# A change to a kernel

A Trainium2 kernel in Tile for eight cores. Each change is traced through the code before it is run; then its result is given, and at the end why.

## The inputs

From the reference program:

~~~python
kernel_name = 'mk_decoder_postln_d1_seqx_r8_0bf160'
~~~

The reference program's inputs, by name, type and shape, before any split over the cores:

~~~text
x: bfloat16 [8, 128, 512]
ctx_4096: bfloat16 [8, 128, 512]
mask_1x1xSxS2_ff0: bfloat16 [1, 1, 128, 128]
L0_xattn_q_proj_w: bfloat16 [4096, 512]
L0_xattn_k_proj_w: bfloat16 [1024, 512]
L0_xattn_v_proj_w: bfloat16 [1024, 512]
L0_xattn_o_proj_w: bfloat16 [512, 4096]
L0_xattn_q_norm_w: bfloat16 [128]
L0_xattn_k_norm_w: bfloat16 [128]
L0_ffn_gate_w: bfloat16 [513, 3]
L0_ffn_gate_b: bfloat16 [3]
L0_ffn_w1: bfloat16 [3, 512, 512]
L0_ffn_b1: bfloat16 [3, 512]
L0_ffn_w2: bfloat16 [3, 512, 512]
L0_ffn_b2: bfloat16 [3, 512]
~~~

## The kernel

This version passes the check below.

~~~python
import numpy as np
import ml_dtypes
import concourse.bass as bass
from concourse import mybir
from concourse.kernels.custom_comms.mesh import (
    tile_mesh_allgather_device,
    tile_mesh_alltoall_device,
)
AX = ("core_a", "core_b", "hbm")
GROUPS = [list(range(8))]
ACT = mybir.ActivationFunctionType
ALU = mybir.AluOpType
X = mybir.AxisListType.X
BF = mybir.dt.bfloat16
F32 = mybir.dt.float32
def input_shard_spec():
    return {
        "x": (None, None, AX),
        "ctx_4096": (AX, None, None),
        "L0_xattn_q_proj_w": (AX, None),
        "L0_xattn_k_proj_w": (AX, None),
        "L0_xattn_v_proj_w": (AX, None),
        "L0_xattn_o_proj_w": (None, AX),
    }
def _constants():
    i = np.arange(128)
    eye = np.eye(128)
    block = np.where((i[:, None] % 16) == (i[None, :] % 16), 0.0, -1e30)
    cb = np.concatenate([eye, 2 * eye, block], axis=1).astype(ml_dtypes.bfloat16)
    ones = np.ones((128, 128))
    row0 = np.zeros((128, 128))
    row0[0] = 1
    vis = int(128 * 0.3)
    tv = np.zeros((128, 2))
    tv[vis:, 0] = 1.0 / ((128 - vis) * 512)
    tv[:vis, 1] = 1.0 / (vis * 512)
    cf = np.concatenate([ones, row0, tv], axis=1).astype(np.float32)
    return cb, cf
def kernel(tc, ins, outs):
    nc = tc.nc
    cb_np, cf_np = _constants()
    cb_dram = nc.inline_tensor(cb_np, name="consts_bf16")
    cf_dram = nc.inline_tensor(cf_np, name="consts_f32")
    x, ctx = ins["x"], ins["ctx_4096"]
    out = outs[0]
    with (
        tc.sbuf_pool(name="once", bufs=1) as pool,
        tc.sbuf_pool(name="work", bufs=3) as work,
        tc.psum_pool(name="ps", bufs=1) as ps,
        tc.manual_schedule(
            engines={
                mybir.EngineType.PE, mybir.EngineType.Activation, mybir.EngineType.DVE, mybir.EngineType.SP,
            }
        ),
    ):
        def after(inst, point):
            tc.add_manual_dep(
                inst.ins, point.ins.name,
                mybir.DependencyInfo(mybir.DependencyClass.Sync, mybir.DependencyReason.DATA),
                reason="spread the loads",
            )
        def pst(name, tag):
            bufs = {"q": 2, "s": 2, "o": 1, "x": 1, "m": 1}[tag]
            return ps.tile([128, 512], F32, name=name, tag=tag, bufs=bufs)
        tbank = ps.tile([128, 2, 512], BF, name="tbank")
        turn = [0]
        def bft(name, tag):
            if tag == "t":
                turn[0] ^= 1
                return tbank[:, turn[0], :]
            bufs = {"q": 2, "s": 2, "o": 1, "x": 1, "m": 1}[tag]
            return ps.tile([128, 1024], BF, name=name, tag=tag, bufs=bufs)
        chain = [None]
        def pl(inst):
            if chain[0] is not None:
                tc.add_manual_dep(
                    inst.ins, chain[0].name,
                    mybir.DependencyInfo(mybir.DependencyClass.NoSync, mybir.DependencyReason.DATA),
                    reason="Pool order",
                )
            chain[0] = inst.ins
            return inst
        def send(kind, dst, src, stream):
            def go():
                if kind == "gather":
                    tile_mesh_allgather_device(
                        tc, dst, src, "R p f -> S p R f", replica_groups=GROUPS, stream=stream
                    )
                else:
                    tile_mesh_alltoall_device(tc, dst, src, replica_groups=GROUPS, stream=stream)
            if chain[0] is None:
                go()
            else:
                with tc.issue_after(chain[0]):
                    go()
            for ins in reversed(nc.cur_bb.bb.instructions):
                if isinstance(ins, mybir.InstRemoteDMABroadcastHostgenTriggerAnt):
                    chain[0] = ins
                    break
        cb = pool.tile([128, 384], BF, name="cb")
        xs = pool.tile([128, 8, 64], BF, name="xs")
        cx = pool.tile([128, 512], BF, name="cx")
        wk = pool.tile([128, 512], BF, name="wk")
        wv = pool.tile([128, 512], BF, name="wv")
        wq = pool.tile([128, 4, 512], BF, name="wq")
        wo = pool.tile([128, 4, 512], BF, name="wo")
        cf = pool.tile([128, 258], F32, name="cf")
        msk = pool.tile([128, 128], BF, name="msk")
        w1 = pool.tile([128, 3, 4, 512], BF, name="w1")
        w2 = pool.tile([128, 3, 4, 512], BF, name="w2")
        nw = pool.tile([128, 2], BF, name="nw")
        b1 = pool.tile([128, 3, 4], BF, name="b1")
        b2 = pool.tile([1, 3 * 512], BF, name="b2")
        gw = pool.tile([128, 4, 3], BF, name="gw")
        gl = pool.tile([1, 6], BF, name="gl")
        nc.sync.dma_start(out=xs[:], in_=x.rearrange("b c l -> c b l"))
        nc.scalar.dma_start(out=cb[:], in_=cb_dram[:, :])
        nc.sync.dma_start(out=cx[:], in_=ctx[0])
        nc.scalar.dma_start(out=wk[:], in_=ins["L0_xattn_k_proj_w"][:, :])
        nc.sync.dma_start(out=wv[:], in_=ins["L0_xattn_v_proj_w"][:, :])
        nc.sync.dma_start(
            out=wq[:], in_=ins["L0_xattn_q_proj_w"].rearrange("(h d) i -> d h i", h=4)
        )
        nc.sync.dma_start(out=nw[:, 0:1], in_=ins["L0_xattn_q_norm_w"][:].unsqueeze(1))
        nc.sync.dma_start(out=nw[:, 1:2], in_=ins["L0_xattn_k_norm_w"][:].unsqueeze(1))
        nc.sync.dma_start(out=msk[:], in_=ins["mask_1x1xSxS2_ff0"][0, 0])
        def load(dst, src_ap, point):
            after(nc.sync.dma_start(out=dst, in_=src_ap), point)
        ident, ident2, block = cb[:, 0:128], cb[:, 128:256], cb[:, 256:384]
        ones_f, row0_f, tv = cf[:, 0:128], cf[:, 128:256], cf[:, 256:258]
        mhalf = pool.tile([128, 8], F32, name="mhalf")
        nc.vector.memset(mhalf[:], -0.5)
        base_e = pool.tile([128, 3], F32, name="base_e")
        nc.vector.memset(base_e[:], float(np.e))
        epst = pool.tile([128, 1], F32, name="epst")
        nc.vector.memset(epst[:], 1e-5)
        ones_row = pool.tile([1, 128], BF, name="ones_row")
        nc.vector.memset(ones_row[:], 1.0)
        ones_col = pool.tile([128, 1], BF, name="ones_col")
        nc.vector.memset(ones_col[:], 1.0)
        nc.scalar.preload_act_table_set("natural_log_exp_and_others")
        xr = pool.tile([128, 4, 8, 16], BF, name="xr")
        nc.vector.tensor_copy(xr[:], xs[:].rearrange("c n (g l) -> c g n l", g=4))
        xrf = xr[:].rearrange("c g n l -> c g (n l)")
        def xg(g):
            return xrf[:, g, :]
        def transposes(src, name, tag):
            t = bft(name, tag)
            for k in range(4):
                nc.tensor.transpose(t[:, 128 * k : 128 * (k + 1)], src(k), ident)
            return t[:, 0:512].rearrange("p (k d) -> p k d", k=4)
        sm = pool.tile([128, 4, 128], F32, name="sm")
        nmx = pool.tile([128, 4], F32, name="nmx")
        p1 = pool.tile([128, 4, 128], BF, name="p1")
        sum1 = pool.tile([128, 4], F32, name="sum1")
        r1 = pool.tile([128, 4], F32, name="r1")
        pn1 = pool.tile([128, 4, 128], BF, name="pn1")
        pt1 = pool.tile([128, 512], BF, name="pt1")
        xt = pool.tile([128, 4, 128], BF, name="xt")
        ysend = pool.tile([128, 8, 64], BF, name="ysend")
        grs = []
        for hf in range(2):
            gr = pst(f"gr{hf}", "s")
            for g in (0, 1):
                nc.tensor.matmul(
                    gr[:, 128 * g : 128 * (g + 1)], xg(2 * hf + g), xg(2 * hf + g), start=True, stop=True
                )
            grs.append(gr)
        cxt = pool.tile([128, 4, 128], BF, name="cxt")
        cx_ps = transposes(lambda k: cx[:, 128 * k : 128 * (k + 1)], "cx_ps", "o")
        nc.scalar.copy(cxt[:], cx_ps)
        cxa = pool.tile([128, 8, 512], BF, name="cxa")
        send("gather", cxa[:], cxt[:].rearrange("p k t -> p (k t)"), "ctx")
        cxa_v = cxa[:].rearrange("p r (k t) -> p r k t", k=4)
        xt_ps = transposes(xg, "xt_ps", "t")
        for hf in range(2):
            hs = slice(2 * hf, 2 * hf + 2)
            nc.vector.scalar_tensor_tensor(
                sm[:, hs, :], grs[hf][:, 0:256].rearrange("p (g m) -> p g m", g=2),
                float(1.0 / np.sqrt(128.0)), block.unsqueeze(1).broadcast_to([128, 2, 128]),
                ALU.mult, ALU.add,
            )
            nc.vector.tensor_reduce(nmx[:, hs], sm[:, hs, :], X, ALU.max, negate=True)
            for g in (2 * hf, 2 * hf + 1):
                nc.scalar.activation(
                    p1[:, g, :], sm[:, g, :], ACT.Exp, bias=nmx[:, g : g + 1], accum_out=sum1[:, g : g + 1]
                )
        nc.vector.tensor_copy(xt[:], xt_ps)
        wkv = pool.tile([128, 4, 256], BF, name="wkv")
        wk_ps = transposes(lambda k: wk[:, 128 * k : 128 * (k + 1)], "wk_ps", "x")
        y_pss, pt_pss = [], []
        for hf in range(2):
            y_ps = pst(f"y_ps{hf}", "q")
            nc.tensor.matmul(
                y_ps[:, 0:256], ident2, xrf[:, 2 * hf : 2 * hf + 2].rearrange("c g f -> c (g f)"),
                start=True, stop=False,
            )
            y_pss.append(y_ps)
        for hf in range(2):
            hs = slice(2 * hf, 2 * hf + 2)
            nc.vector.reciprocal(r1[:, hs], sum1[:, hs])
            for g in (2 * hf, 2 * hf + 1):
                nc.vector.tensor_scalar(pn1[:, g, :], p1[:, g, :], r1[:, g : g + 1], None, ALU.mult)
        nc.scalar.copy(wkv[:, :, 0:128], wk_ps)
        for hf in range(2):
            pt_ps = bft(f"pt_ps{hf}", "o" if hf else "m")
            for g in (2 * hf, 2 * hf + 1):
                nc.tensor.transpose(pt_ps[:, 128 * (g % 2) : 128 * (g % 2 + 1)], pn1[:, g, :], ident)
            nc.vector.tensor_copy(pt1[:, 256 * hf : 256 * (hf + 1)], pt_ps[:, 0:256])
        for hf in range(2):
            for g in (2 * hf, 2 * hf + 1):
                gs = slice(128 * g, 128 * (g + 1))
                nc.tensor.matmul(
                    y_pss[hf][:, 128 * (g % 2) : 128 * (g % 2 + 1)], xt[:, g, :], pt1[:, gs],
                    start=False, stop=(g % 2 == 1),
                )
            y_out = ysend[:].rearrange("c n (g l) -> c g n l", g=4)[:, 2 * hf : 2 * hf + 2]
            y_in = y_pss[hf][:, 0:256].rearrange("c (g n l) -> c g n l", g=2, n=8)
            if hf:
                y_done = nc.vector.tensor_copy(y_out, y_in)
            else:
                nc.scalar.copy(y_out, y_in)
        wv_ps = transposes(lambda k: wv[:, 128 * k : 128 * (k + 1)], "wv_ps", "s")
        nc.scalar.copy(wkv[:, :, 128:256], wv_ps)
        yr = pool.tile([128, 8, 64], BF, name="yr")
        send("a2a", yr[:], ysend[:], "y")
        load(wo[:], ins["L0_xattn_o_proj_w"].rearrange("(a n) j -> n a j", a=4), y_done)
        nwf = pool.tile([128, 1], F32, name="nwf")
        nc.vector.tensor_scalar(nwf[:], nw[:, 0:1], float(1.0 / np.sqrt(128.0)), None, ALU.mult)
        nc.vector.tensor_tensor(nwf[:], nwf[:], nw[:, 1:2], ALU.mult)
        wqt = pool.tile([128, 4, 4, 128], BF, name="wqt")
        def wq_transpose(h):
            t = transposes(lambda k: wq[:, h, 128 * k : 128 * (k + 1)], f"wq_ps{h}", "t" if h % 2 else "m")
            if h % 2:
                nc.scalar.copy(wqt[:, h], t)
            else:
                nc.vector.tensor_copy(wqt[:, h], t)
        kv = pool.tile([128, 8, 256], BF, name="kv")
        ksq = pool.tile([128, 8], F32, name="ksq")
        kln = pool.tile([128, 8], F32, name="kln")
        krs = pool.tile([128, 8], F32, name="krs")
        kn = pool.tile([128, 8, 128], BF, name="kn")
        kt = pool.tile([128, 8, 128], BF, name="kt")
        def kv_proj(bp):
            kp = pst(f"kv_ps{bp}", "q" if bp < 2 else "s")
            for j in range(2):
                for k in range(4):
                    nc.tensor.matmul(
                        kp[:, 256 * j : 256 * (j + 1)], cxa_v[:, 2 * bp + j, k, :], wkv[:, k, :],
                        start=(k == 0), stop=(k == 3),
                    )
            nc.scalar.copy(kv[:, 2 * bp : 2 * bp + 2, :].rearrange("p b f -> p (b f)"), kp[:])
        def k_squares(bp):
            for b in (2 * bp, 2 * bp + 1):
                junk = work.tile([128, 128], BF, name="junk")
                nc.vector.scalar_tensor_tensor(
                    junk[:], kv[:, b, 0:128], 1.0 / 128, kv[:, b, 0:128], ALU.mult, ALU.mult,
                    accum_out=ksq[:, b : b + 1],
                )
        def k_rstd(q):
            c4 = slice(4 * q, 4 * q + 4)
            nc.scalar.activation(kln[:, c4], ksq[:, c4], ACT.Ln, bias=epst[:])
            nc.scalar.activation(krs[:, c4], kln[:, c4], ACT.Exp, scale=-0.5)
        def k_scale(q):
            for b in range(4 * q, 4 * q + 4):
                if b % 2:
                    nc.scalar.activation(kn[:, b, :], kv[:, b, 0:128], ACT.Copy, scale=krs[:, b : b + 1])
                else:
                    nc.vector.tensor_scalar(kn[:, b, :], kv[:, b, 0:128], krs[:, b : b + 1], None, ALU.mult)
        def k_transpose(q):
            t = bft(f"kt_ps{q}", "t")
            for j in range(4):
                nc.tensor.transpose(t[:, 128 * j : 128 * (j + 1)], kn[:, 4 * q + j, :], ident)
            nc.vector.tensor_scalar(
                kt[:, 4 * q : 4 * q + 4, :].rearrange("p b t -> p (b t)"), t[:, 0:512], nwf[:], None, ALU.mult
            )
        wot = pool.tile([128, 4, 4, 128], BF, name="wot")
        def wo_transpose(h):
            t = transposes(lambda k: wo[:, k, 128 * h : 128 * (h + 1)], f"wo_ps{h}", "x")
            if h == 3:
                nc.scalar.copy(wot[:, h], t)
            else:
                nc.vector.tensor_copy(wot[:, h], t)
        def stats(src, name):
            st = pool.tile([128, 6], F32, name=name + "_st")
            nc.vector.bn_stats(st[:], src)
            mv = pool.tile([128, 2], F32, name=name + "_mv")
            nc.vector.bn_aggr(mv[:], st[:])
            return mv
        def rstd(mv, name):
            ve = pool.tile([128, 1], F32, name=name + "_ve")
            rs = pool.tile([128, 1], F32, name=name + "_rs")
            nc.vector.tensor_scalar(ve[:], mv[:, 1:2], 1e-5, None, ALU.add)
            pl(nc.gpsimd.tensor_tensor(rs[:], ve[:], mhalf[:, 0:1], ALU.pow))
            return rs
        wq_transpose(0)
        wq_transpose(1)
        kv_proj(0)
        yrf = yr[:].rearrange("p r l -> p (r l)")
        mv1 = stats(yrf, "ln1")
        yc = pool.tile([128, 512], BF, name="yc")
        nc.vector.tensor_scalar(yc[:], yrf, mv1[:, 0:1], None, ALU.subtract)
        yt = pool.tile([128, 514], BF, name="yt")
        ev1 = pool.tile([128, 1], F32, name="ev1")
        nc.vector.tensor_scalar(ev1[:], mv1[:, 1:2], 1e-5, 1e-5, ALU.add, ALU.mult)
        nc.vector.tensor_copy(yt[:, 512:513], ev1[:])
        nc.vector.tensor_tensor(yt[:, 513:514], ev1[:], yt[:, 512:513], ALU.subtract)
        yt_ps = transposes(lambda k: yc[:, 128 * k : 128 * (k + 1)], "yt_ps", "t")
        nc.vector.tensor_copy(yt[:, 0:512].rearrange("p (k t) -> p k t", k=4), yt_ps)
        ya = pool.tile([128, 8, 514], BF, name="ya")
        send("gather", ya[:], yt[:], "x1")
        ya_v = ya[:, :, 0:512].rearrange("p r (k t) -> p r k t", k=4)
        va = pool.tile([128, 8, 1], F32, name="va")
        ln1 = pool.tile([128, 1], F32, name="ln1")
        rs1 = pool.tile([128, 1], F32, name="rs1")
        nc.scalar.activation(ln1[:], mv1[:, 1:2], ACT.Ln, bias=epst[:])
        nc.scalar.activation(rs1[:], ln1[:], ACT.Exp, scale=-0.5)
        x1f = pool.tile([128, 512], F32, name="x1f")
        x1h = pool.tile([128, 512], BF, name="x1h")
        x1l = pool.tile([128, 512], BF, name="x1l")
        kv_proj(1)
        k_squares(0)
        wo_transpose(0)
        kv_proj(2)
        k_squares(1)
        k_rstd(0)
        wo_transpose(1)
        k_scale(0)
        kv_proj(3)
        nc.vector.tensor_scalar(x1f[:], yrf, mv1[:, 0:1], rs1[:], ALU.subtract, ALU.mult)
        k_squares(2)
        woa = []
        def wo_send(hp):
            w = pool.tile([128, 8, 1024], BF, name=f"woa{hp}")
            send(
                "gather", w[:], wot[:, 2 * hp : 2 * hp + 2].rearrange("p h k n -> p (h k n)"), f"wo{hp}"
            )
            woa.append(w[:].rearrange("p r (h j) -> p r h j", h=2))
        units = [(0, 0), (1, 0), (0, 1), (1, 1), (2, 0), (2, 1), (3, 0), (3, 1)]
        qts, q2s, sps, rqs, pes, smes, pns, tps, pts = ({} for _ in range(9))
        ots, oas, xos = {}, {}, []
        def u_q(u, fast=False):
            h, th = units[u]
            qp = pst(f"q_ps{u}", "q")
            for k in range(4):
                nc.tensor.matmul(
                    qp[:], wqt[:, h, k, :], ya_v[:, 4 * th : 4 * th + 4, k, :], start=(k == 0), stop=(k == 3)
                )
            qt = work.tile([128, 512], BF, name="qt", bufs=5)
            q2 = work.tile([128, 512], BF, name="q2", bufs=4)
            nc.scalar.copy(qt[:], qp[:])
            if fast:
                nc.vector.tensor_tensor(q2[:], qt[:], qt[:], ALU.mult)
            else:
                pl(nc.gpsimd.tensor_tensor(q2[:], qt[:], qt[:], ALU.mult))
            qts[u], q2s[u] = qt, q2
        def u_sumsq(u, fast=False):
            th = units[u][1]
            qs = pst(f"qs{u}", "m")
            for i in range(4):
                nc.tensor.matmul(
                    qs[:, i : i + 1], q2s[u][:, 128 * i : 128 * (i + 1)], ones_col[:], start=True, stop=True
                )
            qms = work.tile([128, 4], F32, name="qms", bufs=4)
            nc.vector.scalar_tensor_tensor(
                qms[:], qs[:, 0:4], 1.0 / 128, va[:, 4 * th : 4 * th + 4, 0], ALU.mult, ALU.add
            )
            rq = work.tile([128, 4], F32, name="rq", bufs=4)
            if fast:
                qln = work.tile([128, 4], F32, name="qln")
                nc.scalar.activation(qln[:], qms[:], ACT.Ln)
                nc.scalar.activation(rq[:], qln[:], ACT.Exp, scale=-0.5)
            else:
                pl(nc.gpsimd.tensor_tensor(rq[:], qms[:], mhalf[:, 0:4], ALU.pow))
            rqs[u] = rq
        def u_scores(u):
            th = units[u][1]
            sp = pst(f"s_ps{u}", "s")
            for i in range(4):
                nc.tensor.matmul(
                    sp[:, 128 * i : 128 * (i + 1)], qts[u][:, 128 * i : 128 * (i + 1)], kt[:, 4 * th + i, :],
                    start=True, stop=True,
                )
            sps[u] = sp
        def u_softmax(u):
            sl = work.tile([128, 4, 128], F32, name="sl", bufs=2)
            for i in range(4):
                nc.vector.scalar_tensor_tensor(
                    sl[:, i, :], sps[u][:, 128 * i : 128 * (i + 1)], rqs[u][:, i : i + 1], msk[:],
                    ALU.mult, ALU.add,
                )
            nm = work.tile([128, 4], F32, name="nm")
            nc.vector.tensor_reduce(nm[:], sl[:], X, ALU.max, negate=True)
            pe = work.tile([128, 4, 128], BF, name="pe")
            sme = work.tile([128, 4], F32, name="sme")
            for i in range(4):
                nc.scalar.activation(
                    pe[:, i, :], sl[:, i, :], ACT.Exp, bias=nm[:, i : i + 1], accum_out=sme[:, i : i + 1]
                )
            pes[u], smes[u] = pe, sme
        def u_norm(u):
            rse = work.tile([128, 4], F32, name="rse")
            nc.vector.reciprocal(rse[:], smes[u][:])
            pn = work.tile([128, 4, 128], BF, name="pn")
            for i in range(4):
                nc.vector.tensor_scalar(pn[:, i, :], pes[u][:, i, :], rse[:, i : i + 1], None, ALU.mult)
            pns[u] = pn
        def u_transpose(u):
            tp = bft(f"p_ps{u}", "t")
            for i in range(4):
                nc.tensor.transpose(tp[:, 128 * i : 128 * (i + 1)], pns[u][:, i, :], ident)
            tps[u] = tp
        def u_pt(u):
            pt = work.tile([128, 512], BF, name="pt")
            nc.vector.tensor_copy(pt[:], tps[u][:, 0:512])
            pts[u] = pt
        def u_av(u):
            h, th = units[u]
            if th == 0:
                ots[h] = pool.tile([128, 8, 128], BF, name=f"ot{h}")
            op = pst(f"o_ps{u}", "o")
            for i in range(4):
                nc.tensor.matmul(
                    op[:, 128 * i : 128 * (i + 1)], kv[:, 4 * th + i, 128:256],
                    pts[u][:, 128 * i : 128 * (i + 1)], start=True, stop=True,
                )
            done = nc.scalar.copy(
                ots[h][:, 4 * th : 4 * th + 4, :].rearrange("p b t -> p (b t)"), op[:]
            )
            if th == 1:
                oas[h] = pool.tile([128, 8, 128], BF, name=f"oa{h}")
                send("a2a", oas[h][:], ots[h][:], f"o{h}")
            return done
        def o_proj(h, lo, hi):
            for r in range(lo, hi):
                nc.tensor.matmul(
                    xos[0][:], oas[h][:, r, :], woa[h // 2][:, r, h % 2, :], start=False, stop=(h == 3 and r == 7)
                )
        wo_send(0)
        u_q(0, fast=True)
        k_transpose(0)
        u_q(1, fast=True)
        nc.vector.tensor_tensor(va[:], ya[:, :, 512:513], ya[:, :, 513:514], ALU.add)
        u_sumsq(0, fast=True)
        u_scores(0)
        k_squares(3)
        u_sumsq(1, fast=True)
        k_rstd(1)
        k_scale(1)
        wq_transpose(2)
        u_q(2)
        wq_transpose(3)
        def o_seed():
            xos.append(pst("xo", "x"))
            xo = xos[0]
            nc.tensor.matmul(xo[:], ident, x1h[:], start=True, stop=False)
            nc.tensor.matmul(xo[:], ident, x1l[:], start=False, stop=False)
        def residual():
            pl(nc.gpsimd.tensor_copy(x1h[:], x1f[:]))
            pl(nc.gpsimd.tensor_tensor(x1l[:], x1f[:], x1h[:], ALU.subtract))
        filler = {
            0: [lambda: k_transpose(1), lambda: wo_transpose(2)],
            1: [lambda: wo_transpose(3), lambda: wo_send(1)],
            3: [residual],
            5: [o_seed],
            6: [lambda: o_proj(0, 0, 4)],
            7: [lambda: o_proj(0, 4, 8)],
            8: [lambda: o_proj(1, 0, 4)],
            9: [lambda: o_proj(1, 4, 8)],
        }
        ffn_loads = {
            2: [(w1, "L0_ffn_w1", 2), (w1, "L0_ffn_w1", 0)],
            3: [(w1, "L0_ffn_w1", 1), (w2, "L0_ffn_w2", 2)],
            4: [(w2, "L0_ffn_w2", 0), (w2, "L0_ffn_w2", 1)],
        }
        for s in range(10):
            if s + 1 < 8:
                u_scores(s + 1)
            if s + 3 < 8:
                u_q(s + 3)
            if s < 8:
                u_softmax(s)
            if 0 <= s - 2 < 8:
                u_pt(s - 2)
                done = u_av(s - 2)
                for dst, src_name, e in ffn_loads.get(s - 2, ()):
                    load(dst[:, e], ins[src_name][e].rearrange("(k p) f -> p k f", p=128), done)
                if s - 2 == 2:
                    load(cf[:], cf_dram[:, :], done)
                    load(b1[:], ins["L0_ffn_b1"].rearrange("e (k p) -> p e k", p=128), done)
                    load(b2[:], ins["L0_ffn_b2"][:, :].flatten().unsqueeze(0), done)
                    load(gw[:], ins["L0_ffn_gate_w"][0:512, :].rearrange("(k p) e -> p k e", p=128), done)
                    load(gl[:, 0:3], ins["L0_ffn_gate_w"][512:513, :], done)
                    load(gl[:, 3:6], ins["L0_ffn_gate_b"][:].unsqueeze(0), done)
            if 0 <= s - 1 < 8:
                u_norm(s - 1)
            if s + 2 < 8:
                u_sumsq(s + 2)
            for f in filler.get(s, ()):
                f()
            if 0 <= s - 1 < 8:
                u_transpose(s - 1)
        nc.scalar.preload_act_table_set("gelu_and_others")
        o_proj(2, 0, 8)
        b1f = pool.tile([128, 3, 4], F32, name="b1f")
        nc.vector.tensor_copy(b1f[:], b1[:])
        gp = pool.tile([128, 8], F32, name="gp")
        nc.vector.memset(gp[:], -1.0)
        gl_ps = pst("gl_ps", "m")
        nc.tensor.matmul(gl_ps[:, 0:3], ones_row[:], gl[:, 0:3], start=True, stop=True)
        glb = pool.tile([128, 3], F32, name="glb")
        nc.vector.tensor_copy(glb[:], gl_ps[:, 0:3])
        o_proj(3, 0, 8)
        xo = xos[0]
        ye2, ye0 = pst("ye2", "s"), pst("ye0", "s")
        ye1 = [pst("ye1a", "m"), pst("ye1b", "o")]
        for e, y in ((2, ye2), (0, ye0)):
            nc.tensor.matmul(y[:], ones_row[:], b2[:, 512 * e : 512 * (e + 1)], start=True, stop=False)
        for j in range(2):
            nc.tensor.matmul(
                ye1[j][:, 0:256], ones_row[:], b2[:, 512 + 256 * j : 768 + 256 * j], start=True, stop=False
            )
        h2_ps = pst("h_ps2", "q")
        for _ in range(6):
            nc.tensor.matmul(h2_ps[:], ident, x1h[:], start=True, stop=True)
        mv2 = stats(xo[:], "ln2")
        rs2 = rstd(mv2, "ln2")
        x2b = pool.tile([128, 512], BF, name="x2b")
        x2t = pool.tile([128, 4, 128], BF, name="x2t")
        x2f = pool.tile([128, 512], F32, name="x2f")
        x2_ps = bft("x2_ps", "t")
        for j in range(2):
            cs = slice(256 * j, 256 * (j + 1))
            nc.vector.tensor_scalar(x2b[:, cs], xo[:, cs], mv2[:, 0:1], rs2[:], ALU.subtract, ALU.mult)
            for k in (2 * j, 2 * j + 1):
                ks = slice(128 * k, 128 * (k + 1))
                nc.tensor.transpose(x2_ps[:, ks], x2b[:, ks], ident)
        nc.scalar.copy(x2t[:], x2_ps[:, 0:512].rearrange("p (k d) -> p k d", k=4))
        nc.vector.tensor_scalar(x2f[:], xo[:], mv2[:, 0:1], rs2[:], ALU.subtract, ALU.mult)
        ra = pool.tile([128, 1], F32, name="ra")
        nc.vector.tensor_reduce(ra[:], x2f[:], X, ALU.add, apply_absolute_value=True)
        tvr = pool.tile([128, 2], F32, name="tvr")
        nc.vector.tensor_scalar(tvr[:], tv, ra[:], None, ALU.mult)
        def expert_in(e, h_ps):
            for f in range(4):
                for k in range(4):
                    nc.tensor.matmul(
                        h_ps[:, 128 * f : 128 * (f + 1)], w1[:, e, k, 128 * f : 128 * (f + 1)],
                        x2t[:, k, :], start=(k == 0), stop=(k == 3),
                    )
        ats = {e: pool.tile([128, 4, 128], BF, name=f"at{e}") for e in range(3)}
        def expert_act(e, h_ps, func):
            for f in range(4):
                nc.scalar.activation(
                    ats[e][:, f, :], h_ps[:, 128 * f : 128 * (f + 1)], func, bias=b1f[:, e, f : f + 1]
                )
        def expert_out(e, y, cs):
            for f in range(4):
                nc.tensor.matmul(y, ats[e][:, f, :], w2[:, e, f, cs], start=False, stop=(f == 3))
        expert_in(2, h2_ps)
        hb = pool.tile([128, 4, 128], F32, name="hb")
        th = pool.tile([128, 4, 128], F32, name="th")
        for f in range(4):
            nc.vector.tensor_scalar(
                hb[:, f, :], h2_ps[:, 128 * f : 128 * (f + 1)], b1f[:, 2, f : f + 1], 0.5, ALU.add, ALU.mult
            )
        nc.scalar.activation(th[:], hb[:], ACT.Tanh)
        h0_ps = pst("h_ps0", "q")
        expert_in(0, h0_ps)
        rp = pst("r_ps", "x")
        nc.tensor.matmul(rp[:, 0:2], ones_f, tvr[:], start=True, stop=True)
        for k in range(4):
            nc.tensor.matmul(rp[:, 2:5], x2t[:, k, :], gw[:, k, :], start=(k == 0), stop=False)
        nc.tensor.matmul(rp[:, 2:5], ones_row[:], gl[:, 3:6], start=False, stop=True)
        expert_act(0, h0_ps, ACT.Tanh)
        h1_ps = pst("h_ps1", "q")
        expert_in(1, h1_ps)
        expert_act(1, h1_ps, ACT.Gelu)
        def small(n, name):
            return pool.tile([128, n], F32, name=name)
        ratio = small(1, "ratio")
        nc.vector.tensor_scalar(ratio[:], rp[:, 1:2], 1e-8, None, ALU.add)
        nc.vector.reciprocal(ratio[:], ratio[:])
        nc.vector.tensor_tensor(ratio[:], ratio[:], rp[:, 0:1], ALU.mult)
        lg, lgs, lmx = small(3, "lg"), small(3, "lgs"), small(1, "lmx")
        nc.vector.scalar_tensor_tensor(lg[:], glb[:], ratio[:], rp[:, 2:5], ALU.mult, ALU.add)
        nc.vector.tensor_reduce(lmx[:], lg[:], X, ALU.max)
        nc.vector.tensor_scalar(lgs[:], lg[:], lmx[:], None, ALU.subtract)
        pl(nc.gpsimd.tensor_tensor(gp[:, 0:3], base_e[:], lgs[:], ALU.pow))
        nc.vector.scalar_tensor_tensor(ats[2][:], th[:], 1.0, hb[:], ALU.add, ALU.mult)
        expert_out(2, ye2[:], slice(0, 512))
        top, esum, den, tw = small(8, "top"), small(1, "esum"), small(1, "den"), small(2, "tw")
        nc.vector.max(top[:], gp[:])
        nc.vector.tensor_reduce(esum[:], gp[:, 0:3], X, ALU.add)
        p0_ps = pst("p0_ps", "x")
        nc.tensor.matmul(p0_ps[:, 0:4], row0_f, gp[:, 0:4], start=True, stop=True)
        expert_out(0, ye0[:], slice(0, 512))
        nc.vector.scalar_tensor_tensor(den[:], esum[:], 1e-8, top[:, 0:1], ALU.mult, ALU.add)
        nc.vector.tensor_tensor(den[:], den[:], top[:, 1:2], ALU.add)
        p0, cc, rk = small(4, "p0"), small(3, "cc"), small(3, "rk")
        nc.vector.tensor_copy(p0[:], p0_ps[:, 0:4])
        nc.vector.reciprocal(den[:], den[:])
        nc.vector.tensor_tensor(cc[:, 0:2], p0[:, 1:3], p0[:, 0:2], ALU.is_gt)
        nc.vector.tensor_tensor(cc[:, 2:3], p0[:, 2:3], p0[:, 0:1], ALU.is_gt)
        nc.vector.tensor_scalar(tw[:], top[:, 0:2], den[:], None, ALU.mult)
        nc.vector.tensor_tensor(rk[:, 0:1], cc[:, 0:1], cc[:, 2:3], ALU.add)
        nc.vector.scalar_tensor_tensor(rk[:, 1:2], cc[:, 1:2], 1.0, cc[:, 0:1], ALU.add, ALU.subtract)
        nc.vector.scalar_tensor_tensor(rk[:, 2:3], cc[:, 1:2], -1.0, cc[:, 2:3], ALU.mult, ALU.subtract)
        nc.vector.tensor_scalar(rk[:, 2:3], rk[:, 2:3], 2.0, None, ALU.add)
        g1, g2, gg = small(3, "g1"), small(3, "g2"), small(3, "gg")
        nc.vector.tensor_scalar(g1[:], rk[:], 0.0, tw[:, 0:1], ALU.is_equal, ALU.mult)
        nc.vector.tensor_scalar(g2[:], rk[:], 1.0, tw[:, 1:2], ALU.is_equal, ALU.mult)
        nc.vector.tensor_tensor(gg[:], g1[:], g2[:], ALU.add)
        for j in range(2):
            expert_out(1, ye1[j][:, 0:256], slice(256 * j, 256 * (j + 1)))
        acc2, acc0, acc = small(512, "acc2"), small(512, "acc0"), small(512, "acc")
        nc.vector.scalar_tensor_tensor(acc2[:], ye2[:], gg[:, 2:3], x2f[:], ALU.mult, ALU.add)
        nc.vector.scalar_tensor_tensor(acc0[:], ye0[:], gg[:, 0:1], acc2[:], ALU.mult, ALU.add)
        st3, mv3 = small(12, "st3"), small(2, "mv3")
        for j in range(2):
            cs = slice(256 * j, 256 * (j + 1))
            nc.vector.scalar_tensor_tensor(
                acc[:, cs], ye1[j][:, 0:256], gg[:, 1:2], acc0[:, cs], ALU.mult, ALU.add
            )
            nc.vector.bn_stats(st3[:, 6 * j : 6 * (j + 1)], acc[:, cs])
        nc.vector.bn_aggr(mv3[:], st3[:].rearrange("p (c s) -> p c s", c=2))
        rs3 = rstd(mv3, "ln3")
        for hf in range(2):
            res = pool.tile([128, 256], BF, name=f"res{hf}")
            cs = slice(256 * hf, 256 * (hf + 1))
            nc.vector.tensor_scalar(res[:], acc[:, cs], mv3[:, 0:1], rs3[:], ALU.subtract, ALU.mult)
            alls = pool.tile([128, 8, 256], BF, name=f"alls{hf}")
            send("gather", alls[:], res[:], f"out{hf}")
            (nc.scalar if hf else nc.sync).dma_start(
                out=out[:, :, cs].rearrange("b c l -> c b l"), in_=alls[:]
            )
~~~

## The check

Each version is built for the chip and then run in the instruction-level simulator with its race detector on. The run must end, and the outputs must be finite and agree with the reference within bounds. A version can fail by a data race, a semaphore race, a deadlock, NaN or inf, wrong values, a read of memory that it has not written, or a refusal by the build. The simulator fills memory that was never written with NaN and refuses most reads of bytes that still belong to an earlier tile. Tile gives a tile its slot at its first write; tiles of one tag take their slots in the order in which the code first writes them, while other ready work may be reordered; a deadlock over slots is found when the kernel is built.

## Change 1, to the kernel above

~~~diff
--- before.py
+++ after.py
@@ -128,6 +128,8 @@
             after(nc.sync.dma_start(out=dst, in_=src_ap), point)
         ident, ident2, block = cb[:, 0:128], cb[:, 128:256], cb[:, 256:384]
         ones_f, row0_f, tv = cf[:, 0:128], cf[:, 128:256], cf[:, 256:258]
+        warm = pool.tile([128, 512], BF, name="warm")
+        nc.vector.memset(warm[:], 0.5)
         mhalf = pool.tile([128, 8], F32, name="mhalf")
         nc.vector.memset(mhalf[:], -0.5)
         base_e = pool.tile([128, 3], F32, name="base_e")
@@ -139,6 +141,11 @@
         ones_col = pool.tile([128, 1], BF, name="ones_col")
         nc.vector.memset(ones_col[:], 1.0)
         nc.scalar.preload_act_table_set("natural_log_exp_and_others")
+        def keep_warm(bank, n, cols=512):
+            for _ in range(n):
+                nc.tensor.matmul(bank[:, 0:cols], warm[:, 0:128], warm[:, 0:cols], start=True, stop=True)
+        warm_ps = pst("warm_ps", "x")
+        keep_warm(warm_ps, 5)
         xr = pool.tile([128, 4, 8, 16], BF, name="xr")
         nc.vector.tensor_copy(xr[:], xs[:].rearrange("c n (g l) -> c g n l", g=4))
         xrf = xr[:].rearrange("c g n l -> c g (n l)")
@@ -187,7 +194,7 @@
                 )
         nc.vector.tensor_copy(xt[:], xt_ps)
         wkv = pool.tile([128, 4, 256], BF, name="wkv")
-        wk_ps = transposes(lambda k: wk[:, 128 * k : 128 * (k + 1)], "wk_ps", "x")
+        wk_ps = transposes(lambda k: wk[:, 128 * k : 128 * (k + 1)], "wk_ps", "s")
         y_pss, pt_pss = [], []
         for hf in range(2):
             y_ps = pst(f"y_ps{hf}", "q")
@@ -202,7 +209,27 @@
             for g in (2 * hf, 2 * hf + 1):
                 nc.vector.tensor_scalar(pn1[:, g, :], p1[:, g, :], r1[:, g : g + 1], None, ALU.mult)
         nc.scalar.copy(wkv[:, :, 0:128], wk_ps)
+        wqt = pool.tile([128, 4, 4, 128], BF, name="wqt")
+        wqm = pool.tile([128, 4], F32, name="wqm")
+        wqc = pool.tile([128, 4, 512], BF, name="wqc")
+        def wq_mean(h):
+            junkw = work.tile([128, 512], BF, name="junkw")
+            nc.scalar.activation(
+                junkw[:], wq[:, h, :], ACT.Copy, scale=1.0 / 512, accum_out=wqm[:, h : h + 1]
+            )
+        def wq_centre(h):
+            nc.vector.tensor_scalar(wqc[:, h, :], wq[:, h, :], wqm[:, h : h + 1], None, ALU.subtract)
+        def wq_transpose(h, tag, eng):
+            t = transposes(lambda k: wqc[:, h, 128 * k : 128 * (k + 1)], f"wq_ps{h}", tag)
+            if eng == "act":
+                nc.scalar.copy(wqt[:, h], t)
+            else:
+                nc.vector.tensor_copy(wqt[:, h], t)
+        wq_mean(0)
+        keep_warm(warm_ps, 2, 256)
         for hf in range(2):
+            if hf:
+                keep_warm(warm_ps, 2, 256)
             pt_ps = bft(f"pt_ps{hf}", "o" if hf else "m")
             for g in (2 * hf, 2 * hf + 1):
                 nc.tensor.transpose(pt_ps[:, 128 * (g % 2) : 128 * (g % 2 + 1)], pn1[:, g, :], ident)
@@ -220,6 +247,7 @@
                 y_done = nc.vector.tensor_copy(y_out, y_in)
             else:
                 nc.scalar.copy(y_out, y_in)
+                wq_mean(1)
         wv_ps = transposes(lambda k: wv[:, 128 * k : 128 * (k + 1)], "wv_ps", "s")
         nc.scalar.copy(wkv[:, :, 128:256], wv_ps)
         yr = pool.tile([128, 8, 64], BF, name="yr")
@@ -228,13 +256,6 @@
         nwf = pool.tile([128, 1], F32, name="nwf")
         nc.vector.tensor_scalar(nwf[:], nw[:, 0:1], float(1.0 / np.sqrt(128.0)), None, ALU.mult)
         nc.vector.tensor_tensor(nwf[:], nwf[:], nw[:, 1:2], ALU.mult)
-        wqt = pool.tile([128, 4, 4, 128], BF, name="wqt")
-        def wq_transpose(h):
-            t = transposes(lambda k: wq[:, h, 128 * k : 128 * (k + 1)], f"wq_ps{h}", "t" if h % 2 else "m")
-            if h % 2:
-                nc.scalar.copy(wqt[:, h], t)
-            else:
-                nc.vector.tensor_copy(wqt[:, h], t)
         kv = pool.tile([128, 8, 256], BF, name="kv")
         ksq = pool.tile([128, 8], F32, name="ksq")
         kln = pool.tile([128, 8], F32, name="kln")
@@ -261,9 +282,9 @@
             c4 = slice(4 * q, 4 * q + 4)
             nc.scalar.activation(kln[:, c4], ksq[:, c4], ACT.Ln, bias=epst[:])
             nc.scalar.activation(krs[:, c4], kln[:, c4], ACT.Exp, scale=-0.5)
-        def k_scale(q):
+        def k_scale(q, act=()):
             for b in range(4 * q, 4 * q + 4):
-                if b % 2:
+                if b in act:
                     nc.scalar.activation(kn[:, b, :], kv[:, b, 0:128], ACT.Copy, scale=krs[:, b : b + 1])
                 else:
                     nc.vector.tensor_scalar(kn[:, b, :], kv[:, b, 0:128], krs[:, b : b + 1], None, ALU.mult)
@@ -288,36 +309,31 @@
             nc.vector.bn_aggr(mv[:], st[:])
             return mv
         def rstd(mv, name):
-            ve = pool.tile([128, 1], F32, name=name + "_ve")
             rs = pool.tile([128, 1], F32, name=name + "_rs")
-            nc.vector.tensor_scalar(ve[:], mv[:, 1:2], 1e-5, None, ALU.add)
-            pl(nc.gpsimd.tensor_tensor(rs[:], ve[:], mhalf[:, 0:1], ALU.pow))
+            pl(nc.gpsimd.tensor_scalar(rs[:], mv[:, 1:2], 1e-5, -0.5, ALU.add, ALU.pow))
             return rs
-        wq_transpose(0)
-        wq_transpose(1)
-        kv_proj(0)
         yrf = yr[:].rearrange("p r l -> p (r l)")
-        mv1 = stats(yrf, "ln1")
-        yc = pool.tile([128, 512], BF, name="yc")
-        nc.vector.tensor_scalar(yc[:], yrf, mv1[:, 0:1], None, ALU.subtract)
-        yt = pool.tile([128, 514], BF, name="yt")
+        yt = pool.tile([128, 4, 128], BF, name="yt")
+        ya = pool.tile([128, 8, 512], BF, name="ya")
+        ya_v = ya[:].rearrange("p r (k t) -> p r k t", k=4)
+        va = pool.tile([128, 8, 1], F32, name="va")
         ev1 = pool.tile([128, 1], F32, name="ev1")
-        nc.vector.tensor_scalar(ev1[:], mv1[:, 1:2], 1e-5, 1e-5, ALU.add, ALU.mult)
-        nc.vector.tensor_copy(yt[:, 512:513], ev1[:])
-        nc.vector.tensor_tensor(yt[:, 513:514], ev1[:], yt[:, 512:513], ALU.subtract)
-        yt_ps = transposes(lambda k: yc[:, 128 * k : 128 * (k + 1)], "yt_ps", "t")
-        nc.vector.tensor_copy(yt[:, 0:512].rearrange("p (k t) -> p k t", k=4), yt_ps)
-        ya = pool.tile([128, 8, 514], BF, name="ya")
-        send("gather", ya[:], yt[:], "x1")
-        ya_v = ya[:, :, 0:512].rearrange("p r (k t) -> p r k t", k=4)
-        va = pool.tile([128, 8, 1], F32, name="va")
         ln1 = pool.tile([128, 1], F32, name="ln1")
         rs1 = pool.tile([128, 1], F32, name="rs1")
-        nc.scalar.activation(ln1[:], mv1[:, 1:2], ACT.Ln, bias=epst[:])
-        nc.scalar.activation(rs1[:], ln1[:], ACT.Exp, scale=-0.5)
         x1f = pool.tile([128, 512], F32, name="x1f")
         x1h = pool.tile([128, 512], BF, name="x1h")
         x1l = pool.tile([128, 512], BF, name="x1l")
+        wq_centre(0)
+        wq_transpose(0, "m", "dve")
+        wq_centre(1)
+        kv_proj(0)
+        yt_ps = transposes(lambda k: yrf[:, 128 * k : 128 * (k + 1)], "yt_ps", "t")
+        nc.vector.tensor_copy(yt[:], yt_ps)
+        send("gather", ya[:], yt[:].rearrange("p k t -> p (k t)"), "x1")
+        mv1 = stats(yrf, "ln1")
+        nc.vector.tensor_scalar(ev1[:], mv1[:, 1:2], 1e-5, 1e-5, ALU.add, ALU.mult)
+        send("gather", va[:], ev1[:], "var")
+        wq_transpose(1, "t", "act")
         kv_proj(1)
         k_squares(0)
         wo_transpose(0)
@@ -325,10 +341,12 @@
         k_squares(1)
         k_rstd(0)
         wo_transpose(1)
-        k_scale(0)
+        nc.scalar.activation(ln1[:], mv1[:, 1:2], ACT.Ln, bias=epst[:])
+        nc.scalar.activation(rs1[:], ln1[:], ACT.Exp, scale=-0.5)
+        k_scale(0, act=(1, 3))
         kv_proj(3)
-        nc.vector.tensor_scalar(x1f[:], yrf, mv1[:, 0:1], rs1[:], ALU.subtract, ALU.mult)
         k_squares(2)
+        k_transpose(0)
         woa = []
         def wo_send(hp):
             w = pool.tile([128, 8, 1024], BF, name=f"woa{hp}")
@@ -336,7 +354,7 @@
                 "gather", w[:], wot[:, 2 * hp : 2 * hp + 2].rearrange("p h k n -> p (h k n)"), f"wo{hp}"
             )
             woa.append(w[:].rearrange("p r (h j) -> p r h j", h=2))
-        units = [(0, 0), (1, 0), (0, 1), (1, 1), (2, 0), (2, 1), (3, 0), (3, 1)]
+        units = [(h, th) for h in range(4) for th in range(2)]
         qts, q2s, sps, rqs, pes, smes, pns, tps, pts = ({} for _ in range(9))
         ots, oas, xos = {}, {}, []
         def u_q(u, fast=False):
@@ -398,17 +416,22 @@
                     pe[:, i, :], sl[:, i, :], ACT.Exp, bias=nm[:, i : i + 1], accum_out=sme[:, i : i + 1]
                 )
             pes[u], smes[u] = pe, sme
-        def u_norm(u):
+        def u_recip(u):
             rse = work.tile([128, 4], F32, name="rse")
             nc.vector.reciprocal(rse[:], smes[u][:])
-            pn = work.tile([128, 4, 128], BF, name="pn")
-            for i in range(4):
+            pns[u] = rse, work.tile([128, 4, 128], BF, name="pn")
+        def u_norm(u, i, eng):
+            rse, pn = pns[u]
+            if eng == "act":
+                nc.scalar.activation(pn[:, i, :], pes[u][:, i, :], ACT.Copy, scale=rse[:, i : i + 1])
+            elif eng == "pool":
+                pl(nc.gpsimd.tensor_scalar(pn[:, i, :], pes[u][:, i, :], rse[:, i : i + 1], None, ALU.mult))
+            else:
                 nc.vector.tensor_scalar(pn[:, i, :], pes[u][:, i, :], rse[:, i : i + 1], None, ALU.mult)
-            pns[u] = pn
         def u_transpose(u):
             tp = bft(f"p_ps{u}", "t")
             for i in range(4):
-                nc.tensor.transpose(tp[:, 128 * i : 128 * (i + 1)], pns[u][:, i, :], ident)
+                nc.tensor.transpose(tp[:, 128 * i : 128 * (i + 1)], pns[u][1][:, i, :], ident)
             tps[u] = tp
         def u_pt(u):
             pt = work.tile([128, 512], BF, name="pt")
@@ -437,19 +460,20 @@
                     xos[0][:], oas[h][:, r, :], woa[h // 2][:, r, h % 2, :], start=False, stop=(h == 3 and r == 7)
                 )
         wo_send(0)
+        k_squares(3)
         u_q(0, fast=True)
-        k_transpose(0)
+        k_rstd(1)
         u_q(1, fast=True)
-        nc.vector.tensor_tensor(va[:], ya[:, :, 512:513], ya[:, :, 513:514], ALU.add)
         u_sumsq(0, fast=True)
         u_scores(0)
-        k_squares(3)
+        k_scale(1)
+        k_transpose(1)
         u_sumsq(1, fast=True)
-        k_rstd(1)
-        k_scale(1)
-        wq_transpose(2)
+        wq_mean(2)
+        wq_centre(2)
+        wq_transpose(2, "m", "act")
         u_q(2)
-        wq_transpose(3)
+        nc.vector.tensor_scalar(x1f[:], yrf, mv1[:, 0:1], rs1[:], ALU.subtract, ALU.mult)
         def o_seed():
             xos.append(pst("xo", "x"))
             xo = xos[0]
@@ -458,15 +482,19 @@
         def residual():
             pl(nc.gpsimd.tensor_copy(x1h[:], x1f[:]))
             pl(nc.gpsimd.tensor_tensor(x1l[:], x1f[:], x1h[:], ALU.subtract))
+        def wq_last():
+            wq_mean(3)
+            wq_centre(3)
+            wq_transpose(3, "m", "act")
         filler = {
-            0: [lambda: k_transpose(1), lambda: wo_transpose(2)],
+            0: [lambda: wo_transpose(2)],
             1: [lambda: wo_transpose(3), lambda: wo_send(1)],
-            3: [residual],
-            5: [o_seed],
-            6: [lambda: o_proj(0, 0, 4)],
-            7: [lambda: o_proj(0, 4, 8)],
-            8: [lambda: o_proj(1, 0, 4)],
-            9: [lambda: o_proj(1, 4, 8)],
+            2: [wq_last, residual],
+            4: [o_seed],
+            5: [lambda: o_proj(0, 0, 4)],
+            6: [lambda: o_proj(0, 4, 8)],
+            7: [lambda: o_proj(1, 0, 4)],
+            8: [lambda: o_proj(1, 4, 8)],
         }
         ffn_loads = {
             2: [(w1, "L0_ffn_w1", 2), (w1, "L0_ffn_w1", 0)],
@@ -476,12 +504,12 @@
         for s in range(10):
             if s + 1 < 8:
                 u_scores(s + 1)
-            if s + 3 < 8:
-                u_q(s + 3)
-            if s < 8:
-                u_softmax(s)
             if 0 <= s - 2 < 8:
                 u_pt(s - 2)
+            if 0 <= s - 1 < 8:
+                u_recip(s - 1)
+                u_norm(s - 1, 3, "pool" if s < 8 else "dve")
+            if 0 <= s - 2 < 8:
                 done = u_av(s - 2)
                 for dst, src_name, e in ffn_loads.get(s - 2, ()):
                     load(dst[:, e], ins[src_name][e].rearrange("(k p) f -> p k f", p=128), done)
@@ -493,13 +521,24 @@
                     load(gl[:, 0:3], ins["L0_ffn_gate_w"][512:513, :], done)
                     load(gl[:, 3:6], ins["L0_ffn_gate_b"][:].unsqueeze(0), done)
             if 0 <= s - 1 < 8:
-                u_norm(s - 1)
+                u_norm(s - 1, 2, "act")
+            if s + 3 < 8:
+                u_q(s + 3)
+            if s < 8:
+                u_softmax(s)
+            if 0 <= s - 1 < 8:
+                u_norm(s - 1, 0, "dve")
+                u_norm(s - 1, 1, "dve")
             if s + 2 < 8:
                 u_sumsq(s + 2)
-            for f in filler.get(s, ()):
-                f()
+            if s < 6:
+                for f in filler.get(s, ()):
+                    f()
             if 0 <= s - 1 < 8:
                 u_transpose(s - 1)
+            if s >= 6:
+                for f in filler.get(s, ()):
+                    f()
         nc.scalar.preload_act_table_set("gelu_and_others")
         o_proj(2, 0, 8)
         b1f = pool.tile([128, 3, 4], F32, name="b1f")
@@ -521,8 +560,7 @@
                 ye1[j][:, 0:256], ones_row[:], b2[:, 512 + 256 * j : 768 + 256 * j], start=True, stop=False
             )
         h2_ps = pst("h_ps2", "q")
-        for _ in range(6):
-            nc.tensor.matmul(h2_ps[:], ident, x1h[:], start=True, stop=True)
+        keep_warm(h2_ps, 5)
         mv2 = stats(xo[:], "ln2")
         rs2 = rstd(mv2, "ln2")
         x2b = pool.tile([128, 512], BF, name="x2b")
@@ -536,9 +574,10 @@
                 ks = slice(128 * k, 128 * (k + 1))
                 nc.tensor.transpose(x2_ps[:, ks], x2b[:, ks], ident)
         nc.scalar.copy(x2t[:], x2_ps[:, 0:512].rearrange("p (k d) -> p k d", k=4))
+        ra = pool.tile([128, 1], F32, name="ra")
+        absx = pool.tile([128, 512], BF, name="absx")
+        nc.scalar.activation(absx[:], x2b[:], ACT.Abs, accum_out=ra[:])
         nc.vector.tensor_scalar(x2f[:], xo[:], mv2[:, 0:1], rs2[:], ALU.subtract, ALU.mult)
-        ra = pool.tile([128, 1], F32, name="ra")
-        nc.vector.tensor_reduce(ra[:], x2f[:], X, ALU.add, apply_absolute_value=True)
         tvr = pool.tile([128, 2], F32, name="tvr")
         nc.vector.tensor_scalar(tvr[:], tv, ra[:], None, ALU.mult)
         def expert_in(e, h_ps):
@@ -557,25 +596,15 @@
         def expert_out(e, y, cs):
             for f in range(4):
                 nc.tensor.matmul(y, ats[e][:, f, :], w2[:, e, f, cs], start=False, stop=(f == 3))
-        expert_in(2, h2_ps)
-        hb = pool.tile([128, 4, 128], F32, name="hb")
-        th = pool.tile([128, 4, 128], F32, name="th")
-        for f in range(4):
-            nc.vector.tensor_scalar(
-                hb[:, f, :], h2_ps[:, 128 * f : 128 * (f + 1)], b1f[:, 2, f : f + 1], 0.5, ALU.add, ALU.mult
-            )
-        nc.scalar.activation(th[:], hb[:], ACT.Tanh)
         h0_ps = pst("h_ps0", "q")
         expert_in(0, h0_ps)
+        expert_act(0, h0_ps, ACT.Tanh)
         rp = pst("r_ps", "x")
         nc.tensor.matmul(rp[:, 0:2], ones_f, tvr[:], start=True, stop=True)
         for k in range(4):
             nc.tensor.matmul(rp[:, 2:5], x2t[:, k, :], gw[:, k, :], start=(k == 0), stop=False)
         nc.tensor.matmul(rp[:, 2:5], ones_row[:], gl[:, 3:6], start=False, stop=True)
-        expert_act(0, h0_ps, ACT.Tanh)
-        h1_ps = pst("h_ps1", "q")
-        expert_in(1, h1_ps)
-        expert_act(1, h1_ps, ACT.Gelu)
+        expert_in(2, h2_ps)
         def small(n, name):
             return pool.tile([128, n], F32, name=name)
         ratio = small(1, "ratio")
@@ -587,14 +616,24 @@
         nc.vector.tensor_reduce(lmx[:], lg[:], X, ALU.max)
         nc.vector.tensor_scalar(lgs[:], lg[:], lmx[:], None, ALU.subtract)
         pl(nc.gpsimd.tensor_tensor(gp[:, 0:3], base_e[:], lgs[:], ALU.pow))
-        nc.vector.scalar_tensor_tensor(ats[2][:], th[:], 1.0, hb[:], ALU.add, ALU.mult)
-        expert_out(2, ye2[:], slice(0, 512))
+        hb = pool.tile([128, 4, 128], F32, name="hb")
+        th = pool.tile([128, 4, 128], F32, name="th")
+        for f in range(4):
+            nc.vector.tensor_scalar(
+                hb[:, f, :], h2_ps[:, 128 * f : 128 * (f + 1)], b1f[:, 2, f : f + 1], 0.5, ALU.add, ALU.mult
+            )
+        nc.scalar.activation(th[:], hb[:], ACT.Tanh)
+        h1_ps = pst("h_ps1", "q")
+        expert_in(1, h1_ps)
+        expert_act(1, h1_ps, ACT.Gelu)
+        expert_out(0, ye0[:], slice(0, 512))
         top, esum, den, tw = small(8, "top"), small(1, "esum"), small(1, "den"), small(2, "tw")
         nc.vector.max(top[:], gp[:])
         nc.vector.tensor_reduce(esum[:], gp[:, 0:3], X, ALU.add)
         p0_ps = pst("p0_ps", "x")
         nc.tensor.matmul(p0_ps[:, 0:4], row0_f, gp[:, 0:4], start=True, stop=True)
-        expert_out(0, ye0[:], slice(0, 512))
+        nc.vector.scalar_tensor_tensor(ats[2][:], th[:], 1.0, hb[:], ALU.add, ALU.mult)
+        expert_out(2, ye2[:], slice(0, 512))
         nc.vector.scalar_tensor_tensor(den[:], esum[:], 1e-8, top[:, 0:1], ALU.mult, ALU.add)
         nc.vector.tensor_tensor(den[:], den[:], top[:, 1:2], ALU.add)
         p0, cc, rk = small(4, "p0"), small(3, "cc"), small(3, "rk")
@@ -614,13 +653,13 @@
         for j in range(2):
             expert_out(1, ye1[j][:, 0:256], slice(256 * j, 256 * (j + 1)))
         acc2, acc0, acc = small(512, "acc2"), small(512, "acc0"), small(512, "acc")
-        nc.vector.scalar_tensor_tensor(acc2[:], ye2[:], gg[:, 2:3], x2f[:], ALU.mult, ALU.add)
-        nc.vector.scalar_tensor_tensor(acc0[:], ye0[:], gg[:, 0:1], acc2[:], ALU.mult, ALU.add)
+        nc.vector.scalar_tensor_tensor(acc0[:], ye0[:], gg[:, 0:1], x2f[:], ALU.mult, ALU.add)
+        nc.vector.scalar_tensor_tensor(acc2[:], ye2[:], gg[:, 2:3], acc0[:], ALU.mult, ALU.add)
         st3, mv3 = small(12, "st3"), small(2, "mv3")
         for j in range(2):
             cs = slice(256 * j, 256 * (j + 1))
             nc.vector.scalar_tensor_tensor(
-                acc[:, cs], ye1[j][:, 0:256], gg[:, 1:2], acc0[:, cs], ALU.mult, ALU.add
+                acc[:, cs], ye1[j][:, 0:256], gg[:, 1:2], acc2[:, cs], ALU.mult, ALU.add
             )
             nc.vector.bn_stats(st3[:, 6 * j : 6 * (j + 1)], acc[:, cs])
         nc.vector.bn_aggr(mv3[:], st3[:].rearrange("p (c s) -> p c s", c=2))
~~~

### Trace

1. Hunks in order.
 - New SBUF `warm` [128,512] BF with a DVE memset; `keep_warm`; PSUM tile `warm_ps` on tag "x"; five matmuls.
 - `wk_ps` moves from tag "x" to "s".
 - `wqt` moves up; `wqm`, `wqc`, `junkw`, `wq_mean`, `wq_centre` and a new `wq_transpose(h, tag, eng)` appear. Two more `keep_warm` bursts and `wq_mean(0)`, `wq_mean(1)` are added.
 - `k_scale` gets an `act` set. `rstd` becomes one Pool `tensor_scalar` with add and pow.
 - `yc` is gone; `yt` is [128,4,128], `ya` [128,8,512]; `va` (F32) comes from a new gather on stream "var".
 - `units` becomes head-major; normalisation splits into `u_recip` and `u_norm(u, i, eng)` over DVE, ACT and Pool. Loop and filler order change.
 - Tail: `ra` from an ACT Abs with `accum_out`; experts reordered; `acc0`/`acc2` swapped.

2. PSUM total: q 2, s 2, o, x, m 1 each, and `tbank`, 2*512*2 = 2048 bytes, one bank. That is eight banks, unchanged, and no tag gains buffers.

3. Tag "x" in write order: `warm_ps`, `wo_ps0`..`wo_ps3`, `xo`, `r_ps`, `p0_ps`. Could a late `keep_warm(warm_ps, 2, 256)` meet another "x" tile? The last burst is at hf=1 of the `pt_ps` loop, before `wo_transpose(0)`. `xo` is written at s=4, after `wo_transpose(3)` at s=1, and next comes `r_ps`, whose slot waits for the `x2f` read of `xo`. That read is earlier in the program and does not need `r_ps`. No cycle.

4. Tag "s": `gr0`, `gr1`, `wk_ps`, `wv_ps`, `kv_ps2`, `kv_ps3`, then `s_ps0`. `wk_ps` needs `gr0` free. Its reader is the DVE `scalar_tensor_tensor` into `sm`, written earlier and needing only `block`. `wv_ps` needs `gr1`, read likewise. Closed.

5. Tag "m": `pt_ps0`, `wq_ps0`, `qs0`, `qs1`, `wq_ps2`, `qs2`, ..., `wq_ps3` at s=2 between `qs4` and `qs5`, then `gl_ps`, `ye1a`. Each is evacuated by a line directly following its writes, so each slot frees before the next write in program order.

6. `tbank` halves: `xt_ps` 1, `yt_ps` 0, `wq_ps1` 1, `kt_ps0` 0, `kt_ps1` 1, `p_ps0` 0, `p_ps1` 1. Is a half rewritten before its reader? `p_ps(u)` is written at s=u+1 and read by `u_pt(u)` at s=u+2, while `p_ps(u+2)` comes at s=u+3. No other "t" tile is made in the loop, since `wq_last` uses "m" and `k_transpose(1)` left the filler. `x2_ps` takes half 0 after `u_pt(7)` at s=9. It is one tile, so Tile tracks both halves and their common bank.

7. Algebra of centring. `wq_mean` sums `wq/512` over the free axis: the mean of a weight row over the 512 inputs. (W - mean W)·y equals W·y - sum(W)·mean(y), which is W·(y - mean y). So raw `yrf` transposes with `wqc` give what `yc` with `wq` gave. The order `wq_mean(0)`, `wq_centre(0)`, `wq_transpose(0)` writes `wqm`, `wqc`, `wqt` before each read; heads 1, 2 and 3 follow the same order. `accum_out` is F32, and `junkw` is the same dtype class as `p1`. Rounding of `wqc` to BF is of the order of that of `wq`; the raw `y` is already BF, so its transpose adds none.

8. `va`: formerly a DVE sum of two BF parts, now F32 [128,8,1] gathered from `ev1` [128,1]. Is `ev1` written before the send? `nc.vector.tensor_scalar(ev1[:], mv1[:, 1:2], ...)` stands directly above it, after `stats`. The reader is `u_sumsq`, with slice `va[:, 4*th : 4*th+4, 0]`, shape [128,4], matching `qs[:, 0:4]`. The value is 1e-5*(var+1e-5) as before. The stream name is unique. The internals of the mesh helper are left out; nothing printed limits a 4-byte row.

9. Head-major units against data. `u_q(0)` and `u_q(1)` use head 0; `u_q(2)`, `u_q(3)` head 1; `u_q(4)` at s=1 and `u_q(5)` head 2, transposed before the loop; `u_q(6)` at s=3 needs head 3, produced by `wq_last` at s=2. `u_scores(1)` at s=0 has th=1 and needs `kt[:, 4:8]`, now written by `k_transpose(1)` before the loop, after `k_rstd(1)` and `k_scale(1)`, themselves after `k_squares(3)`. In order.

10. Output projection. `oas[0]` appears at u=1, s=3; `o_seed` at s=4 uses `x1h`, `x1l` from `residual` at s=2, whose `x1f` precedes the loop. `o_proj(0)` runs at s=5 and 6. `oas[1]` comes at u=3, s=5, used at 7 and 8; `oas[2]` at s=7 and `oas[3]` at s=9 are used after the loop. `woa[1]` exists from s=1. The seed opens the group with `start=True` and no other "x" matmul intervenes.

11. Softmax split. At s=1: `u_recip(0)` reads `smes[0]` from s=0; Pool writes slice 3 of `pn`, ACT slice 2, DVE slices 0 and 1, then `u_transpose(0)` reads all four. At s=8 slice 3 is on DVE; at s=9 nothing is normalised. Every engine index 0..3 is covered. The Pool operands `pe`, `rse`, `pn` are SBUF, so the Trainium skill's ban on GpSimd touching PSUM is kept.

12. Could the reordered Pool chain deadlock? At a middle step, s=4: `u_norm(3,3)`, any a2a send, the q2 of unit 7, the pow of unit 6. Each needs only lines earlier in the program, and the chain itself follows program order. Work slots: `qt` has 5 with about 3 live; `rq` 4 with 2 live; `pe`, `pn`, `rse` 3 with at most 2 live. No slot waits on a later release.

13. `rstd` on Pool reads `mv[:, 1:2]` in SBUF with immediates 1e-5 and -0.5: (var+eps)^-0.5, the same number as before. Pow on Pool was already present in tensor form; whether the immediate form is accepted is not settled by a printed line, but nothing there forbids it.

14. Tail. `h2_ps` receives five warm matmuls, then `expert_in(2, h2_ps)` starts each 128-column group with `start=(k == 0)`, overwriting. Tag "q": `h2_ps`, `h0_ps`, `h1_ps`. `h0_ps` is freed by `expert_act(0)` and `h2_ps` by `hb`, both before `h1_ps` in the program. DVE reaches `hb` after the gate logits, which need `rp`, which needs `tvr`, which needs `ra` from ACT; all are earlier. `p0_ps` needs `rp` free, last read by `lg`.

15. `ra` sums |`x2b`| rather than |`x2f`|: BF rounding averaged over 512 terms, then used in a ratio, so a negligible shift. Abs after the gelu preload: the Trainium skill's ScalarE page says abs is filler in every table set, so no wrong table. The final sum is the same three gated terms plus `x2f`.

16. SBUF: additions are `warm` 1024, `wqc` 4096, `junkw` 3*1024 and `absx` 1024 bytes; `yc` gives back 1024. Large tiles of "once" come to about 173,000 bytes, "work" to about 26,400, small tiles a few thousand: near 202,000 against about 212,900. There is roughly 10 KB to spare.

17. Weighing: no fault was found. The riskiest new access is `va`, filled by a separate tiny gather and read in `u_sumsq`; it closes with `send("gather", va[:], ev1[:], "var")` standing after the `ev1` write and before `u_sumsq(0, fast=True)`. What remains open is acceptance of the new operand forms by the unseen helper and builder. The forecast is a pass.

Verdict before the run: it passes the check (chance of passing: 79 in 100).

### Result

The version was refused by the build.

~~~text
AssertionError: tensor_scalar on nc.gpsimd: op0=add and op1=pow must each be one of bypass, add, subtract, mult, max, min, is_equal, is_gt, is_ge, is_le, is_lt, the Pool engine's TENSOR_SCALAR op set (neuron-cc: NCC_IXCG966 "Instruction engine check failed (Pool)"; a bit-vector op pair is a Vector-engine-only form there, NCC_IBIR766). not_equal and the bit-vector ops run on nc.vector.tensor_scalar; divide, pow, mod and abs_max on neither engine's tensor_scalar
~~~

## Trying a fix

The message refuses a `tensor_scalar` on `nc.gpsimd` with op0=add and op1=pow, because pow is outside the Pool engine's listed op set. The change set this off in `rstd`, with `nc.gpsimd.tensor_scalar(rs[:], mv[:, 1:2], 1e-5, -0.5, ALU.add, ALU.pow)`. Step 13 left acceptance of that form open. `rstd(mv2, "ln2")` and `rstd(mv3, "ln3")` both reach the line. The message also bars pow from the Vector engine's `tensor_scalar`, so moving the fused form to `nc.vector` is no cure. A repair has to add 1e-5 in one instruction and take the power through `tensor_tensor`, with `mhalf` holding -0.5. The add on DVE with the pow on Pool is the pair that passed before. The other new Pool `tensor_scalar`, in `u_norm`, uses only mult, which the list allows.

~~~diff
--- before.py
+++ after.py
@@ -311,5 +311,7 @@
         def rstd(mv, name):
             rs = pool.tile([128, 1], F32, name=name + "_rs")
-            pl(nc.gpsimd.tensor_scalar(rs[:], mv[:, 1:2], 1e-5, -0.5, ALU.add, ALU.pow))
+            ve = pool.tile([128, 1], F32, name=name + "_ve")
+            nc.vector.tensor_scalar(ve[:], mv[:, 1:2], 1e-5, None, ALU.add)
+            pl(nc.gpsimd.tensor_tensor(rs[:], ve[:], mhalf[:, 0:1], ALU.pow))
             return rs
         yrf = yr[:].rearrange("p r l -> p (r l)")
~~~

The refused pair add and pow no longer appears in any `tensor_scalar`. Both calls of `rstd` use forms that the passing kernel already built, and `mhalf` is still set. The two `ve` tiles are tiny, and each is written on DVE directly after its statistics, so no cycle arises. What remains is a fault hidden behind the refusal: the gather of 4-byte rows on stream "var", or the accumulator outputs of Copy and Abs. Slots and space look closed, so a pass is likely. Chance of passing: 80 in 100.

The patched version passed the check.

The pass confirms the cause and shows that the rest of change 1 meets the check, though the patched version was not run on a chip. The patch cures the fault and gives up only the one-instruction `rstd`. No other printed `tensor_scalar` uses pow. "A repair has to [...] take the power through `tensor_tensor`" is too strong: `ln1` and `rs1` reach that power through `ACT.Ln` and `ACT.Exp` with `scale=-0.5`.

## Why change 1 failed

An ALU op is allowed per instruction and per engine: pow is accepted in a Pool `tensor_tensor` and in no `tensor_scalar`. The rule comes from the message, and the builder applies it when it meets the call, so no program comes out. Before the change the lines were protected because DVE did the add alone and the exponent reached Pool as a tensor.

The trace in hindsight. Step 13 went wrong. It reached the deciding line, wrote that acceptance of the immediate form "is not settled by a printed line, but nothing there forbids it", and closed on that absence. It took pow in the Pool `tensor_tensor` as support for pow in a Pool `tensor_scalar`, a different instruction. The printed kernel gave a hint: all its pow calls were `nc.gpsimd.tensor_tensor` with constant tensors `mhalf` and `base_e` built for them, although a scalar exponent would have made `mhalf` needless. That is a hint, not the rule itself.

Step 17 ranked the `va` gather as riskiest and left "new operand forms" as a remainder; the patched version passed with that gather unchanged. Step 11 tested the other new Pool `tensor_scalar` only for memory, not for its op, which turned out to be allowed.

Step 8's "value is 1e-5*(var+1e-5) as before" is slightly loose: formerly the sum of two BF parts approximated that number, now F32 carries it directly. Step 5's claim that each "m" tile is read directly after its writes misses `ye1a`, which only the `acc` lines near the end read; it is the last "m" tile, so no later tile waits for its slot. Step 16's SBUF total was not needed for the result.

To carry over. When a change moves an ALU op to another instruction or another engine, as by folding an add and a Pool `tensor_tensor` with pow into one `tensor_scalar`, check each op against the new instruction's own op set on that engine; pow being accepted in `tensor_tensor` says nothing for `tensor_scalar`.
